# A change to a kernel

A Trainium2 kernel in raw Bass. Each change is traced through the code before it is run; then its result is given, and at the end why.

## The inputs

From the reference program:

~~~python
kernel_name = 'mk_adaln_d1_jaxref_r8_941446'
_drawn_inputs = setup_inputs
def setup_inputs(seed: int=0):
    np.random.seed(seed)
    _w = jnp.asarray
    def _L0_attn_setup():
        import jax, jax.numpy as jnp
        import numpy as np
        B, S, D, DV = (1, 512, 128, 128)
        key = jax.random.key(seed)
        kq, kk, kv, ks, kp = jax.random.split(key, 5)
        return {'q': jax.random.normal(kq, (B, S, D), dtype=jnp.float32), 'k': jax.random.normal(kk, (B, S, D), dtype=jnp.float32), 'v': jax.random.normal(kv, (B, S, DV), dtype=jnp.float32), 'scale_factor': jax.random.normal(ks, (1,), dtype=jnp.float32), 'dropout_p': jax.random.uniform(kp, (1,), dtype=jnp.float32)}
    _L0_attn_in = _L0_attn_setup()
    def _L0_ffn_setup():
        import jax, jax.numpy as jnp
        import numpy as np
        from jax import lax
        D = 128
        H = 512
        E = 8
        TOPK = 2
        key = jax.random.key(seed)
        ks = jax.random.split(key, 7)
        s = 0.02
        return {'x': jax.random.normal(ks[0], (2, 256, D), dtype=jnp.float32), 'W1': jax.random.normal(ks[1], (E, D, H), dtype=jnp.float32) * s, 'b1': jnp.zeros((E, H), dtype=jnp.float32), 'W2': jax.random.normal(ks[2], (E, H, D), dtype=jnp.float32) * s, 'b2': jnp.zeros((E, D), dtype=jnp.float32), 'Wr': jax.random.normal(ks[3], (D, E), dtype=jnp.float32) * s, 'br': jnp.zeros((E,), dtype=jnp.float32)}
    _L0_ffn_in = _L0_ffn_setup()
    _L0_c = _w((lambda *s: np.random.randn(*s).astype(np.float32) * 0.05)(4, 128))
    _L0_wmod = _w((lambda *s: np.random.randn(*s).astype(np.float32) * 0.05)(128, 6 * 128) * 128 ** (-0.5))
    _d = {'L0_attn_q': _L0_attn_in['q'], 'L0_attn_k': _L0_attn_in['k'], 'L0_attn_v': _L0_attn_in['v'], 'L0_attn_scale_factor': _L0_attn_in['scale_factor'], 'L0_attn_dropout_p': _L0_attn_in['dropout_p'], 'L0_ffn_W1': _L0_ffn_in['W1'], 'L0_ffn_b1': _L0_ffn_in['b1'], 'L0_ffn_W2': _L0_ffn_in['W2'], 'L0_ffn_b2': _L0_ffn_in['b2'], 'L0_ffn_Wr': _L0_ffn_in['Wr'], 'L0_ffn_br': _L0_ffn_in['br'], 'L0_c': _L0_c, 'L0_wmod': _L0_wmod}
    _x0 = _d['L0_attn_q']
    _d['L0_attn_q'] = jax.random.normal(jax.random.fold_in(jax.random.key(seed), 1), (4, 1024, 128), dtype=_x0.dtype)
    del _x0
    return _d
def setup_inputs(seed=0):
    import zlib
    import numpy as np
    out = dict(_drawn_inputs(seed))
    spreads = {'L0_ffn_b1': (0.0, 0.8), 'L0_ffn_b2': (0.0, 0.5), 'L0_ffn_br': (0.0, 0.47)}
    factors = {'L0_ffn_W1': 6.13, 'L0_ffn_W2': 5.546, 'L0_ffn_Wr': 3.745}
    for name, (base, spread) in spreads.items():
        noise = np.random.default_rng([zlib.crc32(name.encode()), seed]).standard_normal(out[name].shape)
        drawn = base * np.exp(spread * noise) if base else spread * noise
        out[name] = jnp.asarray(drawn.astype(out[name].dtype))
    for name, factor in factors.items():
        out[name] = (out[name] * factor).astype(out[name].dtype)
    return out
~~~

## The kernel

This version passes the check below. Parts that the changes do not touch are left out, as marked.

~~~python
from contextlib import ExitStack
import concourse.bass as bass
from concourse import mybir
ALU = mybir.AluOpType
ACT = mybir.ActivationFunctionType
F32 = mybir.dt.float32
F32R = mybir.dt.float32r
AX_X = mybir.AxisListType.X
P = 128
TG = 4
GT = TG * P
SPLIT = 2
def adaln_block(nc, q, k, v, W1, b1, W2, b2, Wr, br, c, wmod, out):
    B, S, D = q.shape
    T = k.shape[1]
    E, _, H = W1.shape
    MODS = wmod.shape[1] // D
    KC = T // P
    HC = H // P
    NT = B * S // P
    NG = NT // TG
    GB = NG // B
    STEP = S // 4
    EPS = 1e-5
    R = E * HC + E
    HB = HC // 2
    EW = 2
    NW = 2 * (E // EW)
    GS = 4
    SA, CA, SB, CB, GBM = range(5)
    PART = {SA: 0, CA: 1, SB: 3, CB: 4, GBM: 5}
    GA_PART = 2
    WM_A = 2 * P
    assert D == P and T == GT and GB == 2 and MODS == 6 and KC == 4 and H == GT and E == 8
    with ExitStack() as ctx:
        def sb(name, shape, dt=F32):
            return ctx.enter_context(nc.sbuf_tensor(name, shape, dt))
        def sem(name):
            return ctx.enter_context(nc.semaphore(name))
        x_sb = sb("x_sb", [P, NT, D])
# ... lines 41 to 44 left out
        h2hi = sb("h2hi", [P, 2 * GT], F32R)
# ... lines 46 to 56 left out
        pt = sb("pt", [P, KC, GT])
# ... lines 58 to 60 left out
        h2 = sb("h2", [P, GT])
# ... lines 62 to 83 left out
        st = sb("st", [P, 2, TG, 6])
        mv = sb("mv", [P, 2, TG, 2])
        veps = sb("veps", [P, 2, TG])
# ... lines 87 to 91 left out
        rinv = sb("rinv", [P, TG])
# ... lines 93 to 99 left out
        einv = sb("einv", [P, TG])
        wgt = sb("wgt", [P, TG, E])
        b1c = cols[:, 0:E * HC]
        b2c = cols[:, E * HC:E * HC + E]
        ps = [ctx.enter_context(nc.psum_tensor(f"ps{i}", [P, GT], F32)) for i in range(8)]
        ps_u, ps_o, ps_s, ps_x = ps[0:4], ps[4], ps[5:7], ps[7]
        ps_k, ps_rows, ps_kfac, ps_mod, ps_ga = (ps[0], ps[1], ps[2], ps[1]), ps[5], ps[3], ps[6], ps[4]
        ps_c, ps_mod2 = ps[7], ps[2]
        def first(g):
            return isinstance(g, int) and g == 0
        def scores_bank(n, t):
            return (ps_s[0], ps_s[1], ps_o, ps_u[0])[t] if isinstance(n, int) and n < 2 else ps_s[t % 2]
        def sums_bank(n):
            return ps_u[3] if first(n) else ps_x
        def turned_bank(n, t):
            return ps_u[1 + t % 2] if isinstance(n, int) and n == 1 else ps_x
        ONE = 1
        wm_in = [sem(f"wm_in{i}") for i in range(2)]
        c_in, rows_in, xk_in, k_in, v_in, router_in = map(sem, (
            "c_in", "rows_in", "xk_in", "k_in", "v_in", "router_in"))
        x_in = [sem(f"x_in{i}") for i in range(B)]
        w_in = [sem(f"w_in{i}") for i in range(NW)]
        names = """zeroed ident_ready c_T cc_ready rows_T cols_ready cexp c1 crec sil_ready mod_ps mod_copied
            mod_ready mod_step modg_ready k_stat k_aggr k_var k_rstd xkh_ready kfac_ps kfac_ready ks_ready
            ks_ps kT_ready ga_ps ga_copied ga_step vg_ready w_hi w1_split w2_split""".split()
        names += """stat1 aggr1 var1 rstd1 xhat1 ht_ps ht_ready scores_ready nmax_ready exp_done pt_ps pt_ready
            pv_done x2_done rinv_ready stat2 aggr2 var2 rstd2 xhat2 h2_ps h2_ready h2_split
            log_ps lg_ready top_ready dlt_ready keep_ready ex_ready em_ready esum_ready einv_ready
            wgt_ready gT_ps gT_ready""".split()
        s = {n: sem(n) for n in names}
        names = "u_ready gel_ready sp_hi sp_ready o_ready gated added outT_done fin_ps y_done out_done".split()
        m = {n: sem("moe_" + n) for n in names}
        gbc_in = [sem(f"gbc_in{i}") for i in range(GS)]
        x_dram = q.rearrange("b s d -> (b s) d").rearrange("(n p) d -> p n d", p=P)
        xk_dram = q.rearrange("b (j r) d -> (b j) r d", r=STEP)[:, 0, :]
        out_dram = out.rearrange("b s d -> (b s) d").rearrange("(n p) d -> p n d", p=P)
        k_dram = k[0].rearrange("(n p) d -> p n d", p=P)
        v_dram = v[0].rearrange("(n p) d -> p n d", p=P)
        w1_dram = W1.rearrange("e d h -> d e h")
        w2_dram = W2.rearrange("e (c p) d -> p e c d", p=P)
        def piece(w1, w2, i):
            return (w1, w2)[i % 2][:, EW * (i // 2):EW * (i // 2 + 1), :]
        raw = [wraw[:, 0, :, :], wraw[:, 1, :, :], gbc[:, 0:EW, :], gbc[:, EW:GS, :], msk[:, :, :],
               wraw[:, 0, :, :], wraw[:, 1, :, :], wraw[:, 0, :, :]]
        RAW_WAIT = {4: (s["ga_step"], 4),
                    5: (s["w1_split"], 1), 6: (s["w2_split"], 1), 7: (s["w2_split"], 3)}
        def wait_all(eng, loaded, value, *counted):
            counted = [(of, n if isinstance(n, int) else eng.to_reg(n)) for of, n in counted]
            eng.wait_ge(loaded, value)
            for of, n in counted:
                eng.wait_ge(of, n)
        def slot_cols(t, g):
            if isinstance(g, int):
                return t[:, (g % 2) * GT:(g % 2 + 1) * GT]
            return t[:, bass.ts(g % 2, GT)]
        def batch_cols(t, g, width):
            b = g // GB if isinstance(g, int) else g >> (GB - 1)
            return t[:, b * width:(b + 1) * width] if isinstance(g, int) else t[:, bass.ts(b, width)]
        def group_tiles(g):
            return slice(g * TG, (g + 1) * TG) if isinstance(g, int) else bass.ts(g, TG)
        def col_of(mo, g):
            return mod_g[:, mo, g:g + 1] if isinstance(g, int) else mod_g[:, mo, bass.ds(g, 1)]
        def rounds(eng, do):
            do(0, before=False, att=True, inp=True, soft=False)
            with eng.Fori(1, NG - 2) as g:
                do(g, before=True, att=True, inp=True)
            do(NG - 2, before=True, att=True, inp=False)
            do(NG - 1, before=True, att=False, inp=False)
        with nc.Block() as block:
            @block.sync
            def _(sp):
                sp.dma_start(c_sb[:, :], c).then_inc(c_in, 16)
                sp.dma_start(wm_sb[:, 0:WM_A], wmod[:, 0:WM_A]).then_inc(wm_in[0], 16)
                def load_x(i):
                    t = slice(NT // B * i, NT // B * (i + 1))
                    sp.dma_start(x_sb[:, t, :], x_dram[:, t, :]).then_inc(x_in[i], 16)
                def load_w(i):
                    if i in RAW_WAIT:
                        sp.wait_ge(*RAW_WAIT[i])
                    e0 = EW * (i // 2)
                    dst = raw[i]
                    if i % 2 == 0:
                        sp.dma_start(dst, w1_dram[:, e0:e0 + EW, :]).then_inc(w_in[i], 16)
                    else:
                        for j in range(EW):
                            sp.dma_start(dst[:, j, :].rearrange("p (c d) -> p c d", c=HC),
                                         w2_dram[:, e0 + j, :, :]).then_inc(w_in[i], 16)
                load_x(0)
                sp.dma_start(rows[0:E * HC, :], b1.rearrange("e (c p) -> (e c) p", p=P)).then_inc(rows_in, 16)
                sp.dma_start(rows[E * HC:E * HC + E, :], b2).then_inc(rows_in, 16)
                for i in range(4):
                    load_w(i)
                load_x(1)
                for i in range(4, NW - 1):
                    load_w(i)
                for i in range(2, B):
                    load_x(i)
                def broadcast(g, e):
                    if e == 0:
                        sp.wait_ge(s["gT_ready"], g + 1)
                    if first(g) and e < GS:
                        sp.wait_ge(s["w1_split" if e < EW else "w2_split"], 2)
                    else:
                        sp.wait_ge(m["gated"], E * g + e - GS + 1)
                    sp.dma_start(gbc[:, e % GS, :], gT[e:e + 1, :].unsqueeze(1).to_broadcast([1, P, GT])).then_inc(gbc_in[e % GS], 16)
                def store(g):
                    sp.wait_ge(m["y_done"], g + 1)
                    sp.dma_start(out_dram[:, group_tiles(g), :], x_sb[:, group_tiles(g), :]).then_inc(m["out_done"], 16)
                def round_(g, before, att, inp, soft=True):
                    soft = soft and att
                    for e in range(E):
                        broadcast(g, e)
                        if first(g) and e == GS - 1:
                            load_w(NW - 1)
                    if before:
                        store(g - 1)
                rounds(sp, round_)
                store(NG - 1)
                sp.wait_ge(m["out_done"], 16 * NG)
            @block.gpsimd
            def _(pool):
                pool.memset(mhalf[:, :], -0.5).then_inc(s["zeroed"], 1)
                pool.memset(ident[:, :], 0.0).then_inc(s["zeroed"], 1)
                pool.wait_ge(s["zeroed"], 2)
                pool.affine_select(out=ident[:, :], in_=ident[:, :], compare_op=ALU.not_equal, fill=1.0,
                                   base=0, pattern=[[-1, P]], channel_multiplier=1).then_inc(s["ident_ready"], 1)
                pool.wait_ge(s["k_var"], 1)
                pool.tensor_tensor(kmv[:, 3:4], kmv[:, 2:3], mhalf[0:B * KC, 0:1], ALU.pow).then_inc(s["k_rstd"], 1)
                def root(which, n):
                    pool.wait_ge(s[f"var{which}"], n + 1)
                    pool.tensor_tensor(rstd[:, which - 1, :], veps[:, which - 1, :], mhalf[:, :],
                                       ALU.pow).then_inc(s[f"rstd{which}"], 1)
                def split_w1(i):
                    pool.wait_ge(s["w_hi"], 2 * i + 1)
                    pool.tensor_tensor(piece(w1lo, w2lo, 2 * i), raw[2 * i], piece(w1hi, w2hi, 2 * i).bitcast(F32),
                                       ALU.subtract).then_inc(s["w1_split"], 1)
                def split_input(n):
                    pool.wait_ge(s["h2_ready"], n + 1)
                    pool.tensor_tensor(slot_cols(h2lo, n), h2[:, :], slot_cols(h2hi, n).bitcast(F32),
                                       ALU.subtract).then_inc(s["h2_split"], 1)
                def add(g, e):
                    pool.wait_ge(m["gated"], E * g + e + 1)
                    if e > 1:
                        pool.wait_ge(m["added"], (E - 1) * g + e - 1)
                    pool.tensor_tensor(acc[:, :], acc[:, :], msk[:, e % 2, :], ALU.add).then_inc(m["added"], 1)
                def scale_out(g):
                    wait_all(pool, s["modg_ready"], 1, (m["added"], (E - 1) * (g + 1)), (m["fin_ps"], ONE + g))
                    pool.tensor_tensor(outT[:, :], acc[:, :], col_of(GBM, g).to_broadcast([P, GT]), ALU.mult).then_inc(m["outT_done"], 1)
                root(1, 0)
                pool.wait_ge(v_in, 16)
                pool.wait_ge(s["ga_step"], 4)
                for b in range(B):
                    pool.tensor_tensor(vg[:, b * KC * D:(b + 1) * KC * D].rearrange("p (n d) -> p n d", d=D),
                                       v_sb[:, :].rearrange("p (n d) -> p n d", d=D),
                                       ga_raw[:, b * D:(b + 1) * D].unsqueeze(1).to_broadcast([P, KC, D]),
                                       ALU.mult).then_inc(s["vg_ready"], 1)
                root(1, 1)
                split_w1(0)
# ... lines 258 to 276 left out
            def _(pe):
# ... lines 278 to 283 left out
                def modulate(to, mos):
                    for mo in mos:
                        part = PART[mo]
                        mm = pe.matmul(to[:, mo * B:(mo + 1) * B], wm_sb[:, part * D:(part + 1) * D], sil[:, 2, :],
                                       start=True, stop=True)
                    mm.then_inc(s["mod_ps"], 1)
                modulate(ps_mod, (SA, CA))
                pe.wait_ge(s["xkh_ready"], 1)
# ... lines 292 to 296 left out
                for b in range(B):
                    mm = pe.matmul(ps_ga[:, b * D:(b + 1) * D], sil[:, 2, b:b + 1].to_broadcast([P, P]),
                                   wm_sb[:, GA_PART * D:(GA_PART + 1) * D], start=True, stop=True)
                mm.then_inc(s["ga_ps"], 1)
                def turn(to, of):
                    for t in range(TG):
                        mm = pe.transpose(to[:, t * P:(t + 1) * P], of[:, t, :], ident[:, :])
                    return mm
                def turn_keys(b):
                    pe.wait_ge(s["ks_ready"], b + 1)
                    if b == 2:
                        pe.wait_ge(s["mod_copied"], 1)
                    if b == 3:
                        pe.wait_ge(s["kT_ready"], 2)
                    turn(ps_k[b], ks[:, b, :, :]).then_inc(s["ks_ps"], 1)
                def turn_input(n):
                    pe.wait_ge(s["xhat1"], n + 1)
                    if isinstance(n, int) and n == 1:
                        pe.wait_ge(s["pt_ready"], TG)
                    elif not first(n):
                        pe.wait_ge(s["lg_ready"], n)
                    turn(ps_x, xh[:, 0, :, :]).then_inc(s["ht_ps"], 1)
                def scores(n, t):
                    if t == 0:
                        pe.wait_ge(s["ht_ready"], n + 1)
                    if t >= 2 and not (isinstance(n, int) and n < 2):
                        pe.wait_ge(s["exp_done"], TG * n + t - 1)
                    pe.matmul(scores_bank(n, t)[:, :], ht[:, t * P:(t + 1) * P], batch_cols(kT, n, T),
                              start=True, stop=True).then_inc(s["scores_ready"], 1)
                def turn_probs(n, t):
                    pe.wait_ge(s["exp_done"], TG * n + t + 1)
                    if isinstance(n, int) and n == 1:
                        pe.wait_ge(*(s["kT_ready"], B) if t < 2 else (s["pt_ready"], TG + t - 1))
                    elif t > 0:
                        pe.wait_ge(s["pt_ready"], TG * n + t)
                    elif not first(n):
                        pe.wait_ge(s["gT_ready"], n)
                    turn(turned_bank(n, t), probs[:, t % 2, :].rearrange("p (c n) -> p c n", c=KC)).then_inc(s["pt_ps"], 1)
                def sums(n, tiles=range(TG)):
                    pe.wait_ge(s["pt_ready"], TG * n + tiles[-1] + 1)
                    if isinstance(n, int) and n == 1:
                        pe.wait_ge(s["gT_ready"], 1)
                    for t in tiles:
                        for j in range(KC):
                            mm = pe.matmul(sums_bank(n)[:, t * P:(t + 1) * P], pt[:, j, t * P:(t + 1) * P],
                                           batch_cols(vg, n, KC * D)[:, j * D:(j + 1) * D], start=(j == 0), stop=(j == KC - 1))
                    if tiles[-1] == TG - 1:
                        mm.then_inc(s["pv_done"], 1)
                def turn_input2(n, result):
                    pe.wait_ge(s["xhat2"], n + 1)
                    if first(n):
                        pe.wait_ge(s["ht_ready"], 2)
                    if result:
                        pe.wait_ge(m["y_done"], n - 1)
                    turn(ps_x, xh[:, 1, :, :]).then_inc(s["h2_ps"], 1)
                def logits(n):
                    pe.wait_ge(s["h2_ready"], n + 1)
                    for t in range(TG):
                        mm = pe.matmul(ps_x[:, t * E:(t + 1) * E], h2[:, t * P:(t + 1) * P], wr_sb[:, :],
                                       start=True, stop=True)
                    mm.then_inc(s["log_ps"], 1)
                def turn_gates(n, inp):
                    pe.wait_ge(s["wgt_ready"], n + 1)
                    if not first(n):
                        pe.wait_ge(*(s["ht_ready"], n + 2) if inp else (s["lg_ready"], n + 1))
                    for t in range(TG):
                        mm = pe.transpose(ps_x[0:E, t * P:(t + 1) * P], wgt[:, t, :], ident[:, :])
                    mm.then_inc(s["gT_ps"], 1)
                def turn_out(g, free, count):
                    pe.wait_ge(m["outT_done"], g + 1)
                    pe.wait_ge(free, count)
                    for t in range(TG):
                        mm = pe.transpose(ps_x[:, t * P:(t + 1) * P], outT[:, t * P:(t + 1) * P], ident[:, :])
                    mm.then_inc(m["fin_ps"], 1)
                def up(g, e):
                    if first(g) and e % EW == 0:
                        pe.wait_ge(s["w1_split"], e // EW + 1)
                    if e == 0:
                        pe.wait_ge(s["h2_split"], g + 1)
                    for j in range(HC):
                        if first(g) and e == 0 and j == 1:
# ... lines 378 to 382 left out
                        pe.matmul(ps_u[j][:, :], w1hi[:, e, w], slot_cols(h2lo, g), start=False, stop=False)
                        pe.matmul(ps_u[j][:, :], w1hi[:, e, w], slot_cols(h2hi, g), start=False, stop=True).then_inc(m["u_ready"], 1)
                def down(g, e):
                    i = E * g + e
# ... lines 387 to 390 left out
                    for j in range(HC):
                        if j % HB == 0:
                            pe.wait_ge(m["sp_ready"], 2 * i + j // HB + 1)
                        w, at = slice(j * P, (j + 1) * P), e % 2
                        pe.matmul(ps_o[:, :], w2lo[:, e, w], sphi[:, at, j, :], start=(j == 0), stop=False)
                        pe.matmul(ps_o[:, :], w2hi[:, e, w], splo[:, at, j, :], start=False, stop=False)
                        mm = pe.matmul(ps_o[:, :], w2hi[:, e, w], sphi[:, at, j, :], start=False, stop=(j == HC - 1))
                    mm.then_inc(m["o_ready"], 1)
                turn_keys(0)
                turn_input(0)
                pe.wait_ge(s["cols_ready"], 1)
                pe.wait_ge(s["kT_ready"], 1)
                pe.wait_ge(s["ga_copied"], 1)
                for tile in range(TG):
                    scores(0, tile)
                turn_probs(0, 0)
                turn_keys(1)
                turn_probs(0, 1)
                pe.wait_ge(s["kfac_ready"], B)
                pe.wait_ge(s["vg_ready"], 1)
                sums(0, range(0, 1))
                turn_keys(2)
                turn_probs(0, 2)
                sums(0, range(1, 2))
                turn_keys(3)
                turn_probs(0, 3)
                sums(0, range(2, 3))
                sums(0, range(3, 4))
                turn_input(1)
                for tile in range(TG):
                    scores(1, tile)
                turn_probs(1, 0)
                turn_input2(0, False)
                turn_probs(1, 1)
                pe.wait_ge(router_in, 32)
                logits(0)
                turn_probs(1, 2)
                turn_probs(1, 3)
                up(0, 0)
                pe.wait_ge(s["kT_ready"], B)
                pe.wait_ge(s["vg_ready"], B)
                def round_(g, before, att, inp, soft=True):
# ... lines 433 to 471 left out
            def _(act):
                act.dma_start(xk[:, :], xk_dram).then_inc(xk_in, 16)
                act.dma_start(wm_sb[:, WM_A:], wmod[:, WM_A:]).then_inc(wm_in[1], 16)
                def table(func, at):
                    act.activation(warm[:, at:at + 1], mhalf[:, 0:1], func)
                act.wait_ge(s["zeroed"], 1)
                table(ACT.Exp, 0)
                act.wait_ge(s["cc_ready"], 1)
                act.activation(sil[:, 0, :], cc[:, :], ACT.Exp, scale=-1.0).then_inc(s["cexp"], 1)
                act.dma_start(k_sb[:, :, :], k_dram).then_inc(k_in, 16)
                act.dma_start(v_sb[:, :].rearrange("p (n d) -> p n d", d=D), v_dram).then_inc(v_in, 16)
                act.dma_start(wr_sb[:, :], Wr).then_inc(router_in, 16)
                act.dma_start(br_sb[:, :], br.rearrange("(a e) -> a e", a=1).broadcast_to([P, E])).then_inc(router_in, 16)
                def input_T(n):
                    if first(n):
                        act.wait_ge(s["mod_ready"], 1)
                        act.wait_ge(s["ht_ps"], 1)
                        cols_of = [mod[:, mo, 0:1] for mo in (SA, CA)]
                    else:
                        wait_all(act, s["modg_ready"], 1, (s["ht_ps"], n + 1), (s["scores_ready"], TG * n))
                        cols_of = [col_of(mo, n) for mo in (SA, CA)]
                    act.activation(ht[:, :], ps_x[:, :], ACT.Identity, bias=cols_of[0], scale=cols_of[1]).then_inc(s["ht_ready"], 1)
                def exps(n, t):
                    if t == 0 and not first(n):
                        act.wait_ge(s["rinv_ready"], n)
                    act.wait_ge(s["nmax_ready"], TG * n + t + 1)
                    act.activation(probs[:, t % 2, :], scores_bank(n, t)[:, :], ACT.Exp, bias=nmax[:, t:t + 1],
                                   accum_out=rsum[:, t:t + 1]).then_inc(s["exp_done"], 1)
                def probs_T(n, t):
                    act.wait_ge(s["pt_ps"], TG * n + t + 1)
                    act.activation(pt[:, :, t * P:(t + 1) * P], turned_bank(n, t)[:, :].rearrange("p (c n) -> p c n", c=KC),
                                   ACT.Copy).then_inc(s["pt_ready"], 1)
                def input2_T(n):
                    wait_all(act, s["modg_ready"], 1, (s["h2_ps"], n + 1), *([] if first(n) else [(s["h2_split"], n)]))
                    act.activation(h2[:, :], ps_x[:, :], ACT.Identity, bias=col_of(SB, n), scale=col_of(CB, n))
                    act.activation(slot_cols(h2hi, n), ps_x[:, :], ACT.Identity, bias=col_of(SB, n),
                                   scale=col_of(CB, n)).then_inc(s["h2_ready"], 1)
                def gate_exp(n):
                    act.wait_ge(s["dlt_ready"], n + 1)
                    if not first(n):
                        act.wait_ge(s["em_ready"], n)
                    act.activation(ex[:, :, :], dlt[:, :, :], ACT.Exp).then_inc(s["ex_ready"], 1)
                def gates_T(n):
                    act.wait_ge(s["gT_ps"], n + 1)
                    if not first(n):
                        for i in range(GS):
                            act.wait_ge(gbc_in[i], 16 * (E // GS) * n)
                    act.activation(gT[:, :], ps_x[0:E, :], ACT.Copy).then_inc(s["gT_ready"], 1)
                def hi_w(i):
                    act.wait_ge(w_in[i], 16 if i % 2 == 0 else 16 * EW)
                    act.activation(piece(w1hi, w2hi, i), raw[i],
                                   ACT.Copy).then_inc(s["w_hi"], 1)
                def keys_T(b):
                    act.wait_ge(s["ks_ps"], b + 1)
                    act.activation(kT[:, b * T:(b + 1) * T], ps_k[b][:, :], ACT.Copy).then_inc(s["kT_ready"], 1)
                def gelus(g, e):
                    i = E * g + e
                    for j in range(HC):
                        act.wait_ge(m["u_ready"], HC * i + j + 1)
                        if j % HB == 0 and not (first(g) and e < 2):
                            act.wait_ge(m["sp_ready"], 2 * (i - 2) + j // HB + 1)
                        n = e * HC + j
                        act.activation(gel[:, e % 2, j, :], ps_u[j][:, :], ACT.Gelu,
                                       bias=b1c[:, n:n + 1]).then_inc(m["gel_ready"], 1)
                keys_T(0)
                input_T(0)
                act.wait_ge(s["ga_ps"], 1)
                act.activation(ga_raw[:, :], ps_ga[:, :], ACT.Copy).then_inc(s["ga_copied"], 1)
                exps(0, 0)
                exps(0, 1)
# ... lines 542 to 610 left out
            def _(dve):
# ... lines 612 to 628 left out
                def modulation():
                    dve.wait_ge(s["mod_ps"], 1)
                    dve.tensor_copy(mod[:, SA, :], ps_mod[:, 0:B])
                    dve.tensor_scalar(mod[:, CA, :], ps_mod[:, B:2 * B], 1.0, None, ALU.add).then_inc(s["mod_ready"], 1)
                def modulation_of_groups():
# ... lines 634 to 642 left out
                    dve.tensor_scalar(gsgn[:, 0, :], gsgn[:, 0, :], -1.0, None, ALU.add).then_inc(s["mod_step"], 1)
                    dve.tensor_scalar(gsgn[:, 1, :], gsgn[:, 1, :], 0.25, None, ALU.max).then_inc(s["mod_step"], 1)
                    dve.wait_ge(s["mod_step"], 5)
                    dve.tensor_tensor(mod[:, GBM, :], gsgn[:, 0, :], gsgn[:, 1, :], ALU.mult).then_inc(s["mod_ready"], 1)
                    dve.wait_ge(s["mod_ready"], 2)
                    for g in range(GB):
                        op = dve.tensor_copy(mod_g[:, :, :].rearrange("p m (b g) -> p m b g", g=GB)[:, :, :, g], mod[:, :, :])
                    op.then_inc(s["modg_ready"], 1)
                def key_factors(b):
                    dve.wait_ge(s["kfac_ps"], 1)
                    dve.wait_ge(s["mod_ready"], 1)
                    dve.tensor_scalar(kfac[:, b, :], ps_kfac[:, b * KC:(b + 1) * KC], mod[:, CA, b:b + 1],
                                      mod[:, SA, b:b + 1], ALU.mult, ALU.add).then_inc(s["kfac_ready"], 1)
                def scale_keys(b):
                    dve.wait_ge(k_in, 16)
                    key_factors(b)
                    dve.wait_ge(s["kfac_ready"], b + 1)
                    for j in range(KC):
                        op = dve.tensor_scalar(ks[:, b, j, :], k_sb[:, j, :], kfac[:, b, j:j + 1], None, ALU.mult)
                    op.then_inc(s["ks_ready"], 1)
                def ga_rows():
                    dve.wait_ge(s["ga_copied"], 1)
                    dve.tensor_scalar(ga_sign, ga_raw[:, :], 0.0, 2.0, ALU.is_ge, ALU.mult).then_inc(s["ga_step"], 1)
                    dve.scalar_tensor_tensor(out=ga_abs, in0=ga_raw[:, :], scalar=-1.0, in1=ga_raw[:, :],
                                             op0=ALU.mult, op1=ALU.max).then_inc(s["ga_step"], 1)
                    dve.wait_ge(s["ga_step"], 2)
                    dve.tensor_scalar(ga_abs, ga_abs, 0.25, None, ALU.max).then_inc(s["ga_step"], 1)
                    dve.wait_ge(s["ga_step"], 3)
                    dve.scalar_tensor_tensor(out=ga_raw[:, :], in0=ga_sign, scalar=-1.0, in1=ga_abs,
                                             op0=ALU.add, op1=ALU.mult).then_inc(s["ga_step"], 1)
                def tile_of(n, t):
                    if isinstance(n, int):
                        return x_sb[:, TG * n + t, :]
                    return x_sb[:, bass.ds(TG * n + t, 1), :].rearrange("p a d -> p (a d)")
                def stats(which, n):
                    i = which - 1
                    before = [] if first(n) else [(s[f"aggr{which}"], TG * n)]
                    if which == 2:
                        before.append((s["x2_done"], n + 1))
                    wait_all(dve, x_in[0], 16, *before)
                    for t in range(TG):
                        dve.bn_stats(st[:, i, t, :], tile_of(n, t)).then_inc(s[f"stat{which}"], 1)
                    wait_all(dve, x_in[0], 16, (s[f"stat{which}"], TG * n + TG),
                             *([] if first(n) else [(s[f"xhat{which}"], n)]))
                    for t in range(TG):
                        dve.bn_aggr(mv[:, i, t, :], st[:, i, t, :]).then_inc(s[f"aggr{which}"], 1)
                    dve.wait_ge(s[f"aggr{which}"], TG * n + TG)
                    dve.tensor_scalar(veps[:, i, :], mv[:, i, :, 1], EPS, None, ALU.add).then_inc(s[f"var{which}"], 1)
                def normalize(which, n):
                    i = which - 1
                    dve.wait_ge(s[f"rstd{which}"], n + 1)
                    if not first(n):
                        dve.wait_ge(s[("ht_ps", "h2_ps")[i]], n)
                    for t in range(TG):
                        op = dve.tensor_scalar(xh[:, i, t, :], tile_of(n, t), mv[:, i, t, 0:1], rstd[:, i, t:t + 1],
                                               ALU.subtract, ALU.mult)
                    op.then_inc(s[f"xhat{which}"], 1)
                def maxima(n, t):
                    dve.wait_ge(s["scores_ready"], TG * n + t + 1)
                    dve.tensor_reduce(nmax[:, t:t + 1], scores_bank(n, t)[:, :], AX_X, ALU.max,
                                      negate=True).then_inc(s["nmax_ready"], 1)
                def denominators(n):
                    dve.wait_ge(s["exp_done"], TG * (n + 1))
                    if not first(n):
                        dve.wait_ge(s["x2_done"], n)
                    dve.reciprocal(rinv[:, :], rsum[:, :]).then_inc(s["rinv_ready"], 1)
                def residual(n):
                    dve.wait_ge(s["pv_done"], n + 1)
                    dve.wait_ge(s["rinv_ready"], n + 1)
                    for t in range(TG):
                        xt = tile_of(n, t)
                        op = dve.scalar_tensor_tensor(out=xt, in0=sums_bank(n)[:, t * P:(t + 1) * P], scalar=rinv[:, t:t + 1],
                                                      in1=xt, op0=ALU.mult, op1=ALU.add)
                    op.then_inc(s["x2_done"], 1)
                def gate_logits(n):
                    dve.wait_ge(s["log_ps"], n + 1)
                    dve.wait_ge(router_in, 32)
                    dve.tensor_tensor(lg[:, :, :], ps_x[:, 0:TG * E].rearrange("p (t e) -> p t e", e=E),
                                      br_sb[:, :].unsqueeze(1).to_broadcast([P, TG, E]), ALU.add).then_inc(s["lg_ready"], 1)
                    wait_all(dve, router_in, 32, (s["lg_ready"], n + 1))
                    for t in range(TG):
                        op = dve.max(top[:, t, :], lg[:, t, :])
                    op.then_inc(s["top_ready"], 1)
                    dve.wait_ge(s["top_ready"], n + 1)
                    dve.tensor_tensor(dlt[:, :, :], lg[:, :, :], top[:, :, 0:1].to_broadcast([P, TG, E]),
                                      ALU.subtract).then_inc(s["dlt_ready"], 1)
                    dve.tensor_tensor(keep[:, :, :], lg[:, :, :], top[:, :, 1:2].to_broadcast([P, TG, E]),
                                      ALU.is_ge).then_inc(s["keep_ready"], 1)
                def gate_weights(n):
                    dve.wait_ge(s["ex_ready"], n + 1)
                    dve.wait_ge(s["keep_ready"], n + 1)
                    dve.tensor_tensor(em[:, :, :], ex[:, :, :], keep[:, :, :], ALU.mult).then_inc(s["em_ready"], 1)
                    dve.wait_ge(s["em_ready"], n + 1)
                    dve.tensor_reduce(esum[:, :], em[:, :, :], AX_X, ALU.add).then_inc(s["esum_ready"], 1)
                    dve.wait_ge(s["esum_ready"], n + 1)
                    dve.reciprocal(einv[:, :], esum[:, :]).then_inc(s["einv_ready"], 1)
# ... lines 739 to 741 left out
                    dve.tensor_tensor(wgt[:, :, :], em[:, :, :], einv[:, :].unsqueeze(2).to_broadcast([P, TG, E]),
                                      ALU.mult).then_inc(s["wgt_ready"], 1)
                def split(g, e, half):
                    i = E * g + e
                    c = slice(half * HB, (half + 1) * HB)
                    dve.wait_ge(m["gel_ready"], HC * i + (half + 1) * HB)
                    dve.tensor_copy(sphi[:, e % 2, c, :], gel[:, e % 2, c, :]).then_inc(m["sp_hi"], 1)
                    dve.wait_ge(m["sp_hi"], 2 * i + half + 1)
                    dve.tensor_tensor(splo[:, e % 2, c, :], gel[:, e % 2, c, :], sphi[:, e % 2, c, :].bitcast(F32),
                                      ALU.subtract).then_inc(m["sp_ready"], 1)
                def gate(g, e):
                    i = E * g + e
                    dve.wait_ge(m["o_ready"], i + 1)
                    dve.wait_ge(gbc_in[e % GS], 16 * ((E // GS) * g + e // GS + 1))
                    if e == 0:
                        if not first(g):
                            dve.wait_ge(m["outT_done"], g)
                    elif not (first(g) and e <= 2):
                        dve.wait_ge(m["added"], (E - 1) * g + max(e - 2, 0))
                    dve.scalar_tensor_tensor(out=acc[:, :] if e == 0 else msk[:, e % 2, :], in0=ps_o[:, :],
                                             scalar=b2c[:, e:e + 1], in1=gbc[:, e % GS, :],
                                             op0=ALU.add, op1=ALU.mult).then_inc(m["gated"], 1)
                def finish(g):
                    dve.wait_ge(m["fin_ps"], ONE + g + 1)
                    at = group_tiles(g)
                    dve.tensor_tensor(x_sb[:, at, :], ps_x[:, :].rearrange("p (t d) -> p t d", d=D), x_sb[:, at, :],
                                      ALU.add).then_inc(m["y_done"], 1)
                def split_w2(i):
                    dve.wait_ge(s["w_hi"], 2 * i + 2)
                    dve.tensor_tensor(piece(w1lo, w2lo, 2 * i + 1), raw[2 * i + 1], piece(w1hi, w2hi, 2 * i + 1).bitcast(F32),
                                      ALU.subtract).then_inc(s["w2_split"], 1)
                dve.wait_ge(x_in[0], 16)
                stats(1, 0)
                modulation()
                scale_keys(0)
                normalize(1, 0)
                dve.wait_ge(s["rows_T"], 1)
                dve.tensor_copy(cols[:, :], ps_rows[:, 0:R]).then_inc(s["cols_ready"], 1)
                modulation_of_groups()
                scale_keys(1)
                ga_rows()
                maxima(0, 0)
                maxima(0, 1)
                scale_keys(2)
                maxima(0, 2)
                maxima(0, 3)
                scale_keys(3)
                stats(1, 1)
                denominators(0)
                normalize(1, 1)
                residual(0)
                stats(2, 0)
                maxima(1, 0)
                maxima(1, 1)
                normalize(2, 0)
                maxima(1, 2)
                maxima(1, 3)
                split_w2(0)
                gate_logits(0)
                gate_weights(0)
                denominators(1)
                split_w2(1)
                split(0, 0, 0)
                split(0, 0, 1)
                for i in range(1, B):
                    dve.wait_ge(x_in[i], 16)
                def round_(g, before, att, inp, soft=True):
                    soft = soft and att
                    n = g + 1
                    for e in range(E):
# ... lines 812 to 817 left out
                                maxima(n, 2)
                            if e == 2:
                                denominators(n)
                        if att:
                            if e == 2 and inp:
                                stats(1, n + 1)
                            if e == 3:
                                residual(n)
                        if before and e == (4 if att else 7):
                            finish(g - 1)
                        if att and e == 4:
                            normalize(2, n)
                        if e < E - 1 or att:
                            split(ge, nexte, 0)
                        if soft and e == 1:
                            maxima(n, 3)
                        if att:
                            if e == 5:
                                gate_logits(n)
                            if e == 6 and inp:
                                normalize(1, n + 1)
                            if e == 7:
                                gate_weights(n)
                        if e < E - 1 or att:
                            split(ge, nexte, 1)
# ... lines 843 to 851 left out
                dve.wait_ge(m["added"], (E - 1) * NG - 1)
                dve.tensor_tensor(acc[:, :], acc[:, :], msk[:, (E - 1) % 2, :], ALU.add).then_inc(m["added"], 1)
                dve.wait_ge(m["added"], (E - 1) * NG)
                dve.wait_ge(m["fin_ps"], ONE + NG - 1)
                dve.tensor_scalar(outT[:, :], acc[:, :], col_of(GBM, NG - 1), None, ALU.mult).then_inc(m["outT_done"], 1)
                finish(NG - 1)
_INS = ['L0_attn_q', 'L0_attn_k', 'L0_attn_v', 'L0_ffn_W1', 'L0_ffn_b1', 'L0_ffn_W2', 'L0_ffn_b2',
        'L0_ffn_Wr', 'L0_ffn_br', 'L0_c', 'L0_wmod']
def kernel(**inputs):
# ... lines 861 to 866 left out
    for name in _INS:
        a = _np.ascontiguousarray(inputs[name])
        arrays[f"in_{name}_dram"] = a
        args.append(nc.dram_tensor(f"in_{name}_dram", a.shape, _mybir.dt.from_np(a.dtype), kind="ExternalInput").ap())
    out = nc.dram_tensor("out_0_dram", inputs['L0_attn_q'].shape, _mybir.dt.float32, kind="ExternalOutput").ap()
# ... lines 872 to 875 left out
~~~

## The check

Each version is built for the chip and then run in the instruction-level simulator with its race detector on. The run must end, and the outputs must be finite and agree with the reference within bounds. A version can fail by a data race, a semaphore race, a deadlock, NaN or inf, wrong values, a read of memory that it has not written, or a refusal by the build. The simulator fills memory that was never written with NaN and refuses most reads of bytes that still belong to an earlier tile. The race detector takes semaphore waits and drains, with what follows from them, as order. Queue order serves between TensorE's matmuls and transposes, except in the row-tile case below; on another engine it does not order a compute instruction's write after an earlier compute instruction's read, whatever the distance. It also counts as data races, when nothing orders them, two engines on one PSUM bank and 32-partition quadrant, reads included; two matmuls from different row tiles of one tiling mode into one bank and quadrant; and two Pool instructions in which different Q7 cores both read or both write the same 16 partitions, the cores being counted from each operand's start partition. A wait on an engine's compute instruction covers its earlier compute instructions. Most reads of SBUF or PSUM bytes last written under another tensor's name are refused, padding included.

## Change 1, to the kernel above

~~~diff
--- before.py
+++ after.py
@@ -118,12 +118,13 @@
         c_in, rows_in, xk_in, k_in, v_in, router_in = map(sem, (
             "c_in", "rows_in", "xk_in", "k_in", "v_in", "router_in"))
         x_in = [sem(f"x_in{i}") for i in range(B)]
+        x1_in = sem("x1_in")
         w_in = [sem(f"w_in{i}") for i in range(NW)]
         names = """zeroed ident_ready c_T cc_ready rows_T cols_ready cexp c1 crec sil_ready mod_ps mod_copied
             mod_ready mod_step modg_ready k_stat k_aggr k_var k_rstd xkh_ready kfac_ps kfac_ready ks_ready
             ks_ps kT_ready ga_ps ga_copied ga_step vg_ready w_hi w1_split w2_split""".split()
         names += """stat1 aggr1 var1 rstd1 xhat1 ht_ps ht_ready scores_ready nmax_ready exp_done pt_ps pt_ready
-            pv_done x2_done rinv_ready stat2 aggr2 var2 rstd2 xhat2 h2_ps h2_ready h2_split
+            pv_done x2_tile x2_done rinv_ready stat2 aggr2 var2 rstd2 xhat2 h2_ps h2_ready h2_hi h2_split
             log_ps lg_ready top_ready dlt_ready keep_ready ex_ready em_ready esum_ready einv_ready
             wgt_ready gT_ps gT_ready""".split()
         s = {n: sem(n) for n in names}
@@ -173,6 +174,8 @@
                 def load_x(i):
                     t = slice(NT // B * i, NT // B * (i + 1))
                     sp.dma_start(x_sb[:, t, :], x_dram[:, t, :]).then_inc(x_in[i], 16)
+                def load_x0(g):
+                    sp.dma_start(x_sb[:, group_tiles(g), :], x_dram[:, group_tiles(g), :]).then_inc((x_in[0], x1_in)[g], 16)
                 def load_w(i):
                     if i in RAW_WAIT:
                         sp.wait_ge(*RAW_WAIT[i])
@@ -184,9 +187,10 @@
                         for j in range(EW):
                             sp.dma_start(dst[:, j, :].rearrange("p (c d) -> p c d", c=HC),
                                          w2_dram[:, e0 + j, :, :]).then_inc(w_in[i], 16)
-                load_x(0)
+                load_x0(0)
                 sp.dma_start(rows[0:E * HC, :], b1.rearrange("e (c p) -> (e c) p", p=P)).then_inc(rows_in, 16)
                 sp.dma_start(rows[E * HC:E * HC + E, :], b2).then_inc(rows_in, 16)
+                load_x0(1)
                 for i in range(4):
                     load_w(i)
                 load_x(1)
@@ -234,7 +238,7 @@
                     pool.tensor_tensor(piece(w1lo, w2lo, 2 * i), raw[2 * i], piece(w1hi, w2hi, 2 * i).bitcast(F32),
                                        ALU.subtract).then_inc(s["w1_split"], 1)
                 def split_input(n):
-                    pool.wait_ge(s["h2_ready"], n + 1)
+                    pool.wait_ge(s["h2_hi"], n + 1)
                     pool.tensor_tensor(slot_cols(h2lo, n), h2[:, :], slot_cols(h2hi, n).bitcast(F32),
                                        ALU.subtract).then_inc(s["h2_split"], 1)
                 def add(g, e):
@@ -340,7 +344,6 @@
                         for j in range(KC):
                             mm = pe.matmul(sums_bank(n)[:, t * P:(t + 1) * P], pt[:, j, t * P:(t + 1) * P],
                                            batch_cols(vg, n, KC * D)[:, j * D:(j + 1) * D], start=(j == 0), stop=(j == KC - 1))
-                    if tiles[-1] == TG - 1:
                         mm.then_inc(s["pv_done"], 1)
                 def turn_input2(n, result):
                     pe.wait_ge(s["xhat2"], n + 1)
@@ -400,8 +403,9 @@
                 turn_input(0)
                 pe.wait_ge(s["cols_ready"], 1)
                 pe.wait_ge(s["kT_ready"], 1)
-                pe.wait_ge(s["ga_copied"], 1)
                 for tile in range(TG):
+                    if tile == 2:
+                        pe.wait_ge(s["ga_copied"], 1)
                     scores(0, tile)
                 turn_probs(0, 0)
                 turn_keys(1)
@@ -503,8 +507,7 @@
                                    ACT.Copy).then_inc(s["pt_ready"], 1)
                 def input2_T(n):
                     wait_all(act, s["modg_ready"], 1, (s["h2_ps"], n + 1), *([] if first(n) else [(s["h2_split"], n)]))
-                    act.activation(h2[:, :], ps_x[:, :], ACT.Identity, bias=col_of(SB, n), scale=col_of(CB, n))
-                    act.activation(slot_cols(h2hi, n), ps_x[:, :], ACT.Identity, bias=col_of(SB, n),
+                    act.activation(h2[:, :], ps_x[:, :], ACT.Identity, bias=col_of(SB, n),
                                    scale=col_of(CB, n)).then_inc(s["h2_ready"], 1)
                 def gate_exp(n):
                     act.wait_ge(s["dlt_ready"], n + 1)
@@ -707,13 +710,30 @@
                         dve.wait_ge(s["x2_done"], n)
                     dve.reciprocal(rinv[:, :], rsum[:, :]).then_inc(s["rinv_ready"], 1)
                 def residual(n):
-                    dve.wait_ge(s["pv_done"], n + 1)
+                    dve.wait_ge(s["pv_done"], TG * (n + 1))
                     dve.wait_ge(s["rinv_ready"], n + 1)
                     for t in range(TG):
                         xt = tile_of(n, t)
                         op = dve.scalar_tensor_tensor(out=xt, in0=sums_bank(n)[:, t * P:(t + 1) * P], scalar=rinv[:, t:t + 1],
                                                       in1=xt, op0=ALU.mult, op1=ALU.add)
                     op.then_inc(s["x2_done"], 1)
+                def residual_and_stats(n):
+                    dve.wait_ge(s["rinv_ready"], n + 1)
+                    for t in range(TG):
+                        dve.wait_ge(s["pv_done"], t + 1)
+                        xt = tile_of(n, t)
+                        dve.scalar_tensor_tensor(out=xt, in0=sums_bank(n)[:, t * P:(t + 1) * P], scalar=rinv[:, t:t + 1],
+                                                 in1=xt, op0=ALU.mult, op1=ALU.add).then_inc(
+                                                     s["x2_done" if t == TG - 1 else "x2_tile"], 1)
+                        dve.wait_ge(*(s["x2_done"], 1) if t == TG - 1 else (s["x2_tile"], t + 1))
+                        dve.bn_stats(st[:, 1, t, :], xt).then_inc(s["stat2"], 1)
+                        dve.wait_ge(s["stat2"], t + 1)
+                        dve.bn_aggr(mv[:, 1, t, :], st[:, 1, t, :]).then_inc(s["aggr2"], 1)
+                    dve.wait_ge(s["aggr2"], TG)
+                    dve.tensor_scalar(veps[:, 1, :], mv[:, 1, :, 1], EPS, None, ALU.add).then_inc(s["var2"], 1)
+                def hi_input(n):
+                    dve.wait_ge(s["h2_ready"], n + 1)
+                    dve.tensor_copy(slot_cols(h2hi, n), h2[:, :]).then_inc(s["h2_hi"], 1)
                 def gate_logits(n):
                     dve.wait_ge(s["log_ps"], n + 1)
                     dve.wait_ge(router_in, 32)
@@ -770,9 +790,9 @@
                     dve.wait_ge(s["w_hi"], 2 * i + 2)
                     dve.tensor_tensor(piece(w1lo, w2lo, 2 * i + 1), raw[2 * i + 1], piece(w1hi, w2hi, 2 * i + 1).bitcast(F32),
                                       ALU.subtract).then_inc(s["w2_split"], 1)
+                modulation()
                 dve.wait_ge(x_in[0], 16)
                 stats(1, 0)
-                modulation()
                 scale_keys(0)
                 normalize(1, 0)
                 dve.wait_ge(s["rows_T"], 1)
@@ -786,15 +806,16 @@
                 maxima(0, 2)
                 maxima(0, 3)
                 scale_keys(3)
+                dve.wait_ge(x1_in, 16)
                 stats(1, 1)
                 denominators(0)
                 normalize(1, 1)
-                residual(0)
-                stats(2, 0)
+                residual_and_stats(0)
                 maxima(1, 0)
                 maxima(1, 1)
                 normalize(2, 0)
                 maxima(1, 2)
+                hi_input(0)
                 maxima(1, 3)
                 split_w2(0)
                 gate_logits(0)
@@ -827,6 +848,8 @@
                             finish(g - 1)
                         if att and e == 4:
                             normalize(2, n)
+                        if att and e == 5:
+                            hi_input(n)
                         if e < E - 1 or att:
                             split(ge, nexte, 0)
                         if soft and e == 1:
~~~

### Trace

1. The diff in order.
 - New semaphores: `x1_in`, `x2_tile`, `h2_hi`.
 - sp: `load_x0(0)` and `load_x0(1)` replace `load_x(0)`; they write x_sb tiles 0..3 and 4..7 and count on `x_in[0]` and `x1_in`.
 - Pool: `split_input` waits on `h2_hi` in place of `h2_ready`.
 - PE: `sums` increments `pv_done` once per tile, not once per group.
 - PE: the `ga_copied` wait moves from before scores(0,0) to before scores(0,2).
 - ACT: `input2_T` loses its second activation, the one into h2hi.
 - DVE: `residual` waits `pv_done` at TG*(n+1); the new `residual_and_stats(0)` replaces `residual(0)` and `stats(2, 0)`; `hi_input` writes h2hi from h2.
 - DVE: `modulation()` moves ahead of the x wait; an `x1_in` wait goes before `stats(1, 1)`; `hi_input(0)` goes after maxima(1,2), and `hi_input(n)` runs at e == 5.

2. x loads. NT = 4*1024/128 = 32, so a batch is 8 tiles; `group_tiles(0)` is 0:4 and `group_tiles(1)` is 4:8, which cover the old range. Is any read of tiles 4..7 early? `stats(1, 1)` is the first, behind `dve.wait_ge(x1_in, 16)`, and later uses of those tiles are DVE instructions behind that wait, or the store behind `y_done`. The keys' statistics use `xk`, a separate DMA. `stats(1, 0)` reads 0..3 only, after `x_in[0]` reaches 16. Each semaphore has one DMA, so 16 means the data has landed. Closed.

3. `modulation()` moved first. It waits `mod_ps` 1 and reads ps_mod = ps[6], writing `mod`. It needs nothing of x. The PE side, `modulate(ps_mod, (SA, CA))`, precedes the turns of keys and input. Nothing printed makes `mod_ps` depend on stats(1,0). Lines 612-628, earlier on DVE, are left out, and no fault rests on them.

4. The moved `ga_copied` wait. Which banks do scores(0,0) and scores(0,1) write? `scores_bank` gives ps_s[0] = ps[5] and ps_s[1] = ps[6]; tile 2 gives ps_o = ps[4], which is ps_ga, and the wait now stands just before it. ps[5] was ps_rows: `cols_ready` is waited on first. ps[6] was ps_mod, read by DVE before `mod_ready`; `input_T(0)` waits `mod_ready` 1, and `scores` waits `ht_ready` 1. So both banks are free, and the line `if tile == 2:` keeps the third safe.

5. h2hi. Who writes it before Pool and PE read? `dve.tensor_copy(slot_cols(h2hi, n), h2[:, :])` after `h2_ready` n+1, SBUF to SBUF, F32 to F32R, a legal copy. Pool waits `h2_hi` n+1, and `up` waits `h2_split` g+1 after that. `logits` reads only h2, behind `h2_ready`. Overwriting h2: ACT waits `h2_split` n, which follows `h2_hi` n and so the DVE read; `h2_ps` n+1 comes from PE after logits(n-1). Overwriting slot n%2 of h2hi: its PE readers, the ups of n-2, precede the turn that raised `h2_ps` n+1, which ACT waited for before `h2_ready`. The data order holds.

6. Could `hi_input(0)` ahead of `maxima(1, 3)` block? It needs `turn_input2(0)`, which needs `xhat2` 1 from `normalize(2, 0)`, earlier on DVE, and `ht_ready` 2. It then needs `input2_T(0)` on ACT. If ACT issued exps(1,3) first, that would wait for `nmax_ready` 8 and close a cycle; the ACT order lies in lines 542-610, left out. No verdict is taken from it.

7. Counts of `pv_done`. The increment sits inside `for t in tiles`, so sums(0, ...) gives 1, 2, 3, 4 and group n ends at 4(n+1). `residual(n)` waits TG*(n+1): 8 for n = 1, 32 for n = 7. `residual_and_stats` waits t+1: 1..4. All match. `x2_done` still rises once, at t = 3; `x2_tile` is 1, 2, 3 at the waits t+1. `stat2` and `aggr2` reach 4, matching TG*n at n = 1 in the later `stats(2, 1)`.

8. What did the single increment order? Formerly DVE began reading ps_u[3] only after all four tiles' matmuls had finished. `sums_bank(0)` is `ps_u[3]` = ps[3], one 2 KiB bank of 512 fp32; tile t takes columns 128t..128t+127. Now DVE reads tile 0 after `dve.wait_ge(s["pv_done"], t + 1)` with t = 0, that is 1. PE meanwhile writes tiles 1..3 in that same bank on all 128 partitions. Is there another wait that separates them?

9. From the DVE side: before the first read it has `rinv_ready` 1, from `denominators(0)`, which waits `exp_done` 4; `normalize(1, 1)` waits `rstd1` 2 and `ht_ps` 1; stats(1,1) waits only DVE counts and x. `rstd1` 2 comes from Pool's root(1, 1), behind `vg_ready` work and `var1`. None of these implies `pv_done` 4. The tile 3 matmuls wait `pt_ready` 4, which follows `turn_probs(0, 3)`, and that itself waits `exp_done` 4. So these matmuls lie after `exp_done` 4, as does the DVE read, in parallel.

10. From the PE side: between sums(0, range(0, 1)) and sums(0, range(3, 4)) the waits are `ks_ready` 3 and 4, `mod_copied`, `kT_ready` 2, `exp_done`, and `pt_ready`. `ks_ready` 4 comes from `scale_keys(3)`, which DVE issues before the residual. `kfac_ready` 4 is earlier too, and covers only the older kfac reads of ps[3]. PE never waits on `x2_tile` here. So DVE's read of tile 0, `in0=sums_bank(n)[:, 0:128]`, and PE's write of tile 3 have no order either way.

11. Does disjoint column range excuse it? The Trainium skill's PSUM page says a VectorE read and a TensorE write collide on one bank and quadrant even at disjoint columns. The check counts the same. Reads of tiles 1 and 2 stand likewise against tile 3's matmuls. Later groups use `residual` with the full count, so the fault is confined to group 0.

12. Remaining: `residual_and_stats` uses st, mv and veps index 1 with no earlier user; `veps` is covered by the `aggr2` wait of 4, and Pool reads it after `var2`. Three more semaphores stay below the 256 on the core, of which some are reserved, on the printed names.

13. Weighing: the data flow is sound and the values would likely be right, since columns are disjoint. A deadlock by step 6 is only possible, on unseen lines. The unordered access to bank ps[3] by PE and VectorE follows wholly from printed waits. The forecast is a data race on that PSUM bank, between the first residual tile's read and the fourth tile's matmuls.

Verdict before the run: it fails with a data race (chance of passing: 6 in 100).

### Result

The version failed with a data race.

~~~text
PsumBankConflict: PSUM bank conflict (core 0): DVE READ(ps3) and the earlier PE WRITE(ps3) both use PSUM bank 3, partitions 0-31, and nothing orders them: the earlier instruction is PE instruction #64 and engine DVE is only synchronized with PE instructions through #40.
Prior Instruction I-487 :  PE Matmult out=[dt.float32@ps3_set+256:[[512, 128], [1, 128]]] in=[dt.float32@vg_set+384:[[2048, 128], [1, 128]], dt.float32@pt_set+1792:[[2048, 128], [1, 128]]] start_tensor_calc=False stop_tensor_calc=True tile_size=(128, 128) tile_position=(0, 0)  update:S[pv_done]++1
Current Instruction I-2794 : DVE TensorScalarPtr wait:S[pv_done]>=1 out=[dt.float32@x_sb_set:[[4096, 128], [1, 128]]] in=[dt.float32@ps3_set:[[512, 128], [1, 128]], dt.float32@rinv_set:[[4, 128], [1, 1]], dt.float32@x_sb_set:[[4096, 128], [1, 128]]] op0=AluOpType.mult reverse0=False op1=AluOpType.add reverse1=False apply_transpose=False is_tensor_scalar_addr=False is_scalar_tensor_tensor=True is_tensor_tensor_scan=False negate_second_output=False  update:S[x2_tile]++1
~~~

## Trying a fix

Steps 8 to 11 found this: DVE's wait `pv_done` >= 1 covers PE only through #40, while #64 writes ps3 at offset 256, tile 2's columns. The first read needs the whole group's matmuls behind it, so `residual_and_stats` must wait for TG increments; the per-tile statistics can stay.

~~~diff
--- before.py
+++ after.py
@@ -720,6 +720,6 @@
                 def residual_and_stats(n):
                     dve.wait_ge(s["rinv_ready"], n + 1)
-                    for t in range(TG):
-                        dve.wait_ge(s["pv_done"], t + 1)
+                    dve.wait_ge(s["pv_done"], TG * (n + 1))
+                    for t in range(TG):
                         xt = tile_of(n, t)
                         dve.scalar_tensor_tensor(out=xt, in0=sums_bank(n)[:, t * P:(t + 1) * P], scalar=rinv[:, t:t + 1],
~~~

The fourth increment follows the last matmul into ps3, so PE has left the bank before DVE reads it. No new cycle arises: the kernel before the change waited for that same matmul at this point of DVE's order. The other counts of `pv_done` stay. The remaining risk is a hidden deadlock at `hi_input(0)` or at `hi_input(n)` in the rounds, since ACT's order and PE's rounds are left out. Chance of passing: 85 in 100.

The patched version passed the check.

The run confirms that waiting for all four increments removes the conflict and ends without deadlock; the patched version was not run on a chip. It cures the fault, giving up the overlap of `residual_and_stats` with later tiles' matmuls. Its per-tile statistics stay. The forecast's "the last matmul into ps3" holds for group 0's sums only: `up` writes `ps_u[3]` later, behind `h2_split`. `residual(n)` already waits for its whole group.

## Why change 1 failed

The rule comes from the check: two engines on one PSUM bank and quadrant need an order between them, reads included. The PSUM page agrees even for disjoint columns. Before the change the sole increment of a group came after its last tile, so one wait covered every write.

A chip is exposed to harm: the PSUM page has overlapping accesses raise PSUM_COLLISION, with mostly wrong read data. Whether they overlap in time was not run.

The trace in hindsight. Step 8 decided it, and steps 9 and 10 rightly found no other ordering wait.

Step 13 missed the reported pair: it forecast "the fourth tile's matmuls", but the reported write is of tile 2, the third. Steps 9 and 10 likewise followed tile 3, also unordered, though step 8 had named tiles 1..3. Step 13's remark that the values would likely be right, "since columns are disjoint", does not hold for a chip: disjoint columns do not prevent the collision, and colliding reads mostly return wrong data.

Step 3's statement on lines 612-628 rests on lines that are not printed. Step 5's claims that the ups of n-2 and logits(n-1) precede the turn rest on left-out `round_` lines. Step 6's deadlock doubt is settled: the patched version keeps `hi_input(0)` ahead of `maxima(1, 3)` and ends. It keeps the moved `ga_copied` wait and the h2hi copy too.

To carry over. When a completion count is split so that a consumer can start on part of a result, check whether the producer still writes the same PSUM bank and quadrant for the remaining parts; disjoint columns do not help. Either wait for the last of those writes, or make each remaining write wait for the reads before it, or move the parts to other banks or quadrants and check the next user of each for a wait on the reads.
